# A change to a kernel

A Trainium2 kernel in raw Bass for eight cores. Each change is traced through the code before it is run; then its result is given, and at the end why.

## The inputs

From the reference program:

~~~python
kernel_name = 'mk_seq_postln_d1_jaxref_4096_993f40'
def setup_inputs(seed: int = 0):
    np.random.seed(seed)
    _w = jnp.asarray
    def _L0_attn_setup():
        import jax, jax.numpy as jnp
        import numpy as np
        import math
        HIDDEN = 4096
        N_HEADS = 32
        N_KV_HEADS = 8
        HEAD_DIM = HIDDEN // N_HEADS
        GROUPS = N_HEADS // N_KV_HEADS
        ROPE_THETA = 10000.0
        TOKEN_BUDGET = 128
        INIT_BUDGET = 128
        RECENT_BUDGET = 128
        CHUNK = 16
        B, S = (1, 2048)
        def _rotate_half(x):
            x1, x2 = jnp.split(x, 2, axis=-1)
            return jnp.concatenate([-x2, x1], axis=-1)
        def _rope(seq_len, dtype):
            inv_freq = 1.0 / ROPE_THETA ** (jnp.arange(0, HEAD_DIM, 2, dtype=jnp.float32) / HEAD_DIM)
            freqs = jnp.arange(seq_len, dtype=jnp.float32)[:, None] * inv_freq[None, :]
            emb = jnp.concatenate([freqs, freqs], axis=-1)
            return (jnp.cos(emb).astype(dtype), jnp.sin(emb).astype(dtype))
        key = jax.random.key(seed)
        ks = jax.random.split(key, 5)
        sc = 0.02
        return {'hidden_states': jax.random.normal(ks[0], (B, S, HIDDEN), dtype=jnp.float32), 'wq': jax.random.normal(ks[1], (N_HEADS * HEAD_DIM, HIDDEN), dtype=jnp.float32) * sc, 'wk': jax.random.normal(ks[2], (N_KV_HEADS * HEAD_DIM, HIDDEN), dtype=jnp.float32) * sc, 'wv': jax.random.normal(ks[3], (N_KV_HEADS * HEAD_DIM, HIDDEN), dtype=jnp.float32) * sc, 'wo': jax.random.normal(ks[4], (HIDDEN, N_HEADS * HEAD_DIM), dtype=jnp.float32) * sc}
    _L0_attn_in = _L0_attn_setup()
    def _L0_ffn_setup():
        import jax, jax.numpy as jnp
        import numpy as np
        BATCH, SEQ, D = (2, 2048, 4096)
        K, TOPK, RANK = (64, 16, 16)
        ALPHA = 32.0
        SCALING = ALPHA / RANK
        key = jax.random.key(seed)
        k1, k2, k3, k4 = jax.random.split(key, 4)
        x = jax.random.normal(k1, (BATCH, SEQ, D), dtype=jnp.float32)
        A = jax.random.normal(k2, (K, RANK, D), dtype=jnp.float32) * 0.02
        B = jax.random.normal(k3, (K, D, RANK), dtype=jnp.float32) * 0.02
        Wr = jax.random.normal(k4, (K, D), dtype=jnp.float32) * 0.02
        return {'x': x, 'A': A, 'B': B, 'Wr': Wr}
    _L0_ffn_in = _L0_ffn_setup()
    _d = {
        "L0_attn_hidden_states": _L0_attn_in["hidden_states"],
        "L0_attn_wq": _L0_attn_in["wq"],
        "L0_attn_wk": _L0_attn_in["wk"],
        "L0_attn_wv": _L0_attn_in["wv"],
        "L0_attn_wo": _L0_attn_in["wo"],
        "L0_ffn_A": _L0_ffn_in["A"],
        "L0_ffn_B": _L0_ffn_in["B"],
        "L0_ffn_Wr": _L0_ffn_in["Wr"],
    }
    _x0 = _d["L0_attn_hidden_states"]
    _d["L0_attn_hidden_states"] = jax.random.normal(jax.random.fold_in(jax.random.key(seed), 1), (4, 2048, 4096), dtype=_x0.dtype)
    del _x0
    return _d
~~~

## The kernel

This version passes the check below. Parts that the changes do not touch are left out, as marked.

~~~python
import numpy as np
import contextlib
import concourse.bass as bass
import concourse.mybir as mybir
from concourse.bass_utils import run_bass_kernel_spmd
F32 = mybir.dt.float32
BF16 = mybir.dt.bfloat16
AF = mybir.ActivationFunctionType
ALU = mybir.AluOpType
AX = mybir.AxisListType
NEG = -1e30
D = 4096
HD = 128
NH = 32
NKV = 8
S = 2048
NUNIT = 8
OWN = 1024
SCALE = 1.0 / float(np.sqrt(HD))
ORDER = [7, 0, 6, 1, 5, 2, 4, 3]
NSTEP = NH * NUNIT
def _unit(n):
    return ORDER[n % NUNIT]
def _halves(i):
    return [min(1024, 256 * (i + 1) - 1024 * a) for a in range(1 if i < 4 else 2)]
def _mids(i):
    if i == 0:
        return []
    return [(0, 2 * i)] if i <= 4 else [(0, 8), (8, 2 * i - 8)]
def _sums(counts):
    return [0] + np.cumsum(counts).tolist()
HALF = _sums([len(_halves(_unit(n))) for n in range(NSTEP)])
MULT = _sums([len(_mids(_unit(n))) for n in range(NSTEP)])
MASKED = _sums([1 if _unit(n) else 0 for n in range(NSTEP)])
def _items(q):
    return [("K", 0)] + [("Q", 0)] * (q % 2) + [("K", 1)] + [("V", x) for x in range(4)]
ITEMS = [(q, kind, x) for q in range(4) for kind, x in _items(q)]
NFIRST = len(ITEMS)
FIRST_ROPES = [item for item in ITEMS if item[1] != "V"]
FIRST_BANK = {("K", 0): 0, ("K", 1): 1, ("Q", 0): 2, ("V", 0): 4, ("V", 1): 5, ("V", 2): 6, ("V", 3): 7}
def _jobs():
    jobs = []
    for g in range(NKV):
        if g > 1:
            jobs += [("K", g, q, 6 * g) for q in range(4)]
        if g > 0:
            jobs += [("V", g, q, 6 * g + 1) for q in range(4)]
        for x in range(4):
            if g or x:
                jobs += [("Q", 4 * g + x, hf, 6 * g + 2 + x) for hf in range(2)]
    return jobs
JOBS = _jobs()
ROPES = [len(FIRST_ROPES) + k for k in _sums([1 if kind != "V" else 0 for kind, g, x, b in JOBS])]
VALS = _sums([1 if kind == "V" else 0 for kind, g, x, b in JOBS])
NBLOCK = 48
RING = [b for b in range(4, NBLOCK) if b != 6]
BLOCK_END = {b: j for j, (kind, g, x, b) in enumerate(JOBS)}
Q_READY = {g: ROPES[j + 1] for j, (kind, g, x, b) in enumerate(JOBS) if kind == "Q" and x == 1}
Q_READY[0] = len(FIRST_ROPES)
PER_HEAD = [4, 3, 3, 3] + [4] * (NH - 4)
def _count(kind):
    return 128 if kind == "V" else 32
FEED_SHARE = {7: 5.0, 0: 1.7, 6: 4.2, 1: 2.5, 5: 3.8, 2: 2.9, 4: 3.4, 3: 3.3}
def _plan():
# ... lines 65 to 69 left out
    for n in range(NSTEP + 3):
        row = [0, 0]
        if n < NSTEP:
            jobs_here = PER_HEAD[n // NUNIT]
            for p in range(2):
# ... lines 75 to 83 left out
                if j == len(JOBS) and not tail and ends[j - 1] < (n, p):
                    rots[j - 1] = (n, p)
                    row[p] += 1
                    tail = True
        feed.append(row)
    return feed, ends, rots
FEED, JOB_END, ROT_AT = _plan()
LAST_JOB = JOB_END[len(JOBS) - 1][0]
NSPILL = 28
PART_FROM = 241
def _part_plan():
# ... lines 95 to 98 left out
    for n in slots:
        for p in range(2):
            target += FEED_SHARE[_unit(n)] / total / 2
            upto = min(NUNIT * NSPILL, int(round(target * NUNIT * NSPILL)))
            for k in range(done, upto):
                if k % NSPILL == NSPILL - 1:
                    ends[k // NSPILL] = (n, p)
            feed[n][p] = upto - done
            done = upto
    return feed, ends
PART_FEED, PART_END = _part_plan()
def _jobs_at(table, n, p, kinds):
    return [j for j in range(len(JOBS)) if table[j] == (n, p) and JOBS[j][0] in kinds]
def _transposes():
    order = [("x", u, g) for u in (0, 1) for g in range(4)]
    for u in range(NUNIT):
        order += [("x", u + 2, g) for g in range(4) if u + 2 < NUNIT]
        if u:
            order.append(("h", u - 1, 0))
    order.append(("h", NUNIT - 1, 0))
    return {key: k for k, key in enumerate(order)}
TT = _transposes()
class Tensors:
    pass
def _drams(nc):
    t = Tensors()
    din = lambda n, sh, dt=F32: nc.dram_tensor(n, sh, dt, kind="ExternalInput").ap()
    t.xo = din("xo", [OWN, D])
    t.xk = din("xk", [4, 128, 32 * 512])
    t.wall = din("wall", [NBLOCK, 128, 32 * 128])
    t.wop = din("wop", [32, 128, 8 * 512])
    t.ap = din("ap", [8, 128, 4 * 1024])
    t.wrp = din("wrp", [128, 32 * 64])
    t.bp = din("bp", [8, 128, D])
    t.cosp = din("cosp", [HD, S])
    t.sinp = din("sinp", [HD, S])
    t.cneg0 = din("cneg0", [128, 128], BF16)
    t.cneg = din("cneg", [128, 128], BF16)
    t.tri = din("tri", [128, 128], BF16)
    t.initm = din("initm", [128, 128], BF16)
    t.ident = din("ident", [128, 128], BF16)
    t.rotPT = din("rotPT", [128, 128], BF16)
    t.y = nc.dram_tensor("y", [OWN, D], F32, kind="ExternalOutput").ap()
    t.oscr = nc.dram_tensor("oscr", [128, NUNIT, NH, 128], BF16, kind="Internal").ap()
    t.x1scr = nc.dram_tensor("x1scr", [OWN, D], F32, kind="Internal").ap()
    t.abscr = nc.dram_tensor("abscr", [16, 128, D], BF16, kind="Internal").ap()
    return t
def _allocate(nc, t):
    keep = contextlib.ExitStack()
    sb = lambda n, sh, dt: keep.enter_context(nc.sbuf_tensor(n, sh, dt))
    t.identb = sb("identb", [128, 128], BF16)
    with contextlib.ExitStack() as s:
        sb = lambda n, sh, dt: s.enter_context(nc.sbuf_tensor(n, sh, dt))
# ... lines 152 to 154 left out
        with contextlib.ExitStack() as a:
            a.enter_context(nc.sbuf_tensor("V0skip", [128, 16, 130], BF16))
            t.wq1b = a.enter_context(nc.sbuf_tensor("wq1b", [128, 16 * 128], BF16))
        t.V = [sb(f"V{j}", [128, 16, 130], BF16) for j in range(2)]
        t.Q = [sb(f"Q{j}", [128, OWN], BF16) for j in range(2)]
        with contextlib.ExitStack() as a:
            t.wq1a = a.enter_context(nc.sbuf_tensor("wq1a", [128, 16 * 128], BF16))
# ... lines 162 to 164 left out
        with contextlib.ExitStack() as a:
            t.wq0 = a.enter_context(nc.sbuf_tensor("wq0", [128, 32 * 128], BF16))
            t.wk1 = a.enter_context(nc.sbuf_tensor("wk1", [128, 32 * 128], BF16))
# ... lines 168 to 184 left out
    with contextlib.ExitStack() as s:
        t.pS = [s.enter_context(nc.psum_tensor(f"pS{j}", [128, 1024], F32)) for j in range(2)]
        t.pp = [s.enter_context(nc.psum_tensor(f"pp{j}", [128, 512], F32)) for j in range(2)]
        t.po = [s.enter_context(nc.psum_tensor(f"po{j}", [128, 512], F32)) for j in range(2)]
    with contextlib.ExitStack() as s:
        t.ps = [s.enter_context(nc.psum_tensor(f"ps{j}", [128, 512], F32)) for j in range(8)]
    with contextlib.ExitStack() as s:
        sb = lambda n, sh, dt: s.enter_context(nc.sbuf_tensor(n, sh, dt))
        with contextlib.ExitStack() as a:
            t.OTr = a.enter_context(nc.sbuf_tensor("OTr", [128, NUNIT, NH, 128], BF16))
        with contextlib.ExitStack() as a:
            t.A = [a.enter_context(nc.sbuf_tensor(f"A{j}", [128, 4 * 1024], BF16)) for j in range(8)]
        t.Y = [sb(f"Y{j}", [128, D], F32) for j in range(4)]
        with contextlib.ExitStack() as a:
            t.wo = [a.enter_context(nc.sbuf_tensor(f"wo{j}", [128, 8 * 512], BF16)) for j in range(4)]
        t.B = [sb(f"B{j}", [128, D], BF16) for j in range(4)]
        with contextlib.ExitStack() as a:
            t.part = [a.enter_context(nc.sbuf_tensor(f"part{j}", [128, 512], F32)) for j in range(NUNIT)]
        t.xz = [sb(f"xz{j}", [128, D], F32) for j in range(2)]
        t.z = [sb(f"z{j}", [128, D], BF16) for j in range(NUNIT)]
        t.hgT = [sb(f"hgT{j}", [128, 1024], BF16) for j in range(4)]
        t.wr = sb("wr", [128, 32 * 64], BF16)
        t.bns = sb("bns", [128, 8, 6], F32)
        t.mv = [sb(f"mv{j}", [128, 2], F32) for j in range(2)]
        t.sd = [sb(f"sd{j}", [128, 1], F32) for j in range(2)]
        t.eps = sb("eps", [128, 1], F32)
        t.rstd = [sb(f"rstd{j}", [128, 1], F32) for j in range(2)]
        t.nmr = [sb(f"nmr{j}", [128, 1], F32) for j in range(2)]
        t.R = sb("R", [128, 64], F32)
        t.rep = sb("rep", [128, 64], F32)
        t.t8a = sb("t8a", [128, 8], F32)
        t.t8b = sb("t8b", [128, 8], F32)
        t.ngmr = sb("ngmr", [128, 1], F32)
        t.ee = sb("ee", [128, 64], F32)
        t.g0 = sb("g0", [128, 64], F32)
        t.zg = sb("zg", [128, 1], F32)
        t.rzg = sb("rzg", [128, 1], F32)
        t.G = sb("G", [128, 64], F32)
    t.hg = [t.z[u][:, 0:1024] for u in range(NUNIT)]
    t.hT = [t.hgT[u][:] if u < 4 else t.z[u][:, 1024:2048] for u in range(NUNIT)]
    t.Bp = t.B + t.z[0:4]
    t.yb = [t.Y[u % 4] if u < 6 else t.xz[u % 2] for u in range(NUNIT)]
    with contextlib.ExitStack() as s:
        t.pb = [s.enter_context(nc.psum_tensor(f"pb{j}", [128, 512], F32)) for j in range(8)]
    with contextlib.ExitStack() as s:
        t.ptt = [s.enter_context(nc.psum_tensor(f"ptt{j}", [128, 1024], BF16)) for j in range(2)]
        with contextlib.ExitStack() as a:
            for j in range(2):
                a.enter_context(nc.psum_tensor(f"pskip{j}", [128, 512], F32))
            t.ph = [a.enter_context(nc.psum_tensor(f"ph{j}", [128, 1024], F32)) for j in range(2)]
    keep.close()
SEMS = (
    ["const", "bar", "ones", "cast"]
    + [f"w_in{j}{a}" for j in range(5) for a in "ab"] + [f"xk_in{j}" for j in range(32)] + ["st_mm", "v0_ev"]
    + ["p_mm", "kb_ok", "rot_mm", "m1_ok", "m2_ok", "rope_ok", "v_ev"]
    + ["s_mm", "cm_ok", "t8_ok", "ngm_ok", "m01_ok", "wm_ok", "exp_ok", "p_ok",
       "wn_ok", "n_ok", "pt_in0", "pt_in1", "av_mm", "rz_ok", "o_ev", "ot_tr", "o_out"]
    + [f"ot_in{u}" for u in range(NUNIT)] + ["wp_mm", "wp_ev", "xz_in0", "xz_in1", "wr_in"] + [f"wo_in{j}" for j in range(4)]
    + ["wo_mm", "pc_mm", "w7_mm", "zd_ok", "za_ok"]
    + ["res_ok", "bn_ok", "mv_ok", "eps_ok", "sd_ok", "rstd_ok", "nmr_ok", "x1b_ok", "x1f_ok", "x1_out", "tt_mm", "tt_ev"]
    + [f"a_in{j}" for j in range(8)] + [f"b_in{j}" for j in range(8)] + ["r_mm", "a_mm"]
    + ["rcp_ok", "ga_ok", "gn_ok", "gr_ok", "gb_ok", "ge_ok", "g0_ok", "gz_ok", "g_ok", "hg_ok"]
    + ["b_mm", "zz_ok", "y_ok"] + [f"y_in{j}" for j in range(6)] + [f"y_out{j}" for j in range(4)]
)
CONST_DMAS = 8
def _arrive(eng, s, stage):
    eng.nop().then_inc(s["bar"], 1)
    eng.wait_ge(s["bar"], 5 * stage)
def pe_rotate(te, t, s, r, bank):
    te.wait_ge(s["kb_ok"], r + 1)
    te.matmul(bank[:], t.rotb[:], t.kb[:], start=True, stop=True).then_inc(s["rot_mm"], 1)
def _own(t, x, ch):
    return t.X[:, 2 * x:2 * x + 2, ch, :].rearrange("p a (b c) -> p a b c", c=256)[:, :, :, 128:256]
def pe_start(te, t, s):
    for q in range(4):
        for k in range(8):
            te.wait_ge(s[f"xk_in{8 * q + k}"], 16)
            for kind, x in _items(q):
# ... lines 263 to 283 left out
                if k == 7:
                    ins.then_inc(s["st_mm"], 1)
        for r, item in enumerate(FIRST_ROPES):
            if item[0] == q:
                pe_rotate(te, t, s, r, t.ps[FIRST_BANK[item[1:]]])
def pe_projection(te, t, s):
    for j, (kind, g, x, blk) in enumerate(JOBS):
        bank = t.pp[j % 2]
        place = RING.index(blk) if blk != 3 else 0
# ... lines 293 to 339 left out
def pe_scores(te, t, s, n):
# ... lines 341 to 343 left out
    if n % NUNIT == 0:
        te.wait_ge(s["rope_ok"], Q_READY[h])
    for a, width in enumerate(_halves(i)):
        k = HALF[n] + a
        ps = t.pS[k % 2]
# ... lines 349 to 361 left out
def pe_output(te, t, s, n):
    i, h = _unit(n), n // NUNIT
    te.wait_ge(s[f"pt_in{n % 2}"], 16 * (n // 2 + 1))
    if n % 32 == 0 and n > 0:
        te.wait_ge(s["v_ev"], 4 * (h // 4))
        te.wait_ge(s["ones"], 2)
    if n > 1:
        te.wait_ge(s["o_ev"], n - 1)
    for kt in range(2 * (i + 1)):
        ins = te.matmul(t.po[n % 2][:, 0:129], t.PT[n % 2][:, kt, :],
                        t.V[(h // 4) % 2][:, kt, 0:129], start=(kt == 0), stop=(kt == 2 * i + 1))
    ins.then_inc(s["av_mm"], 1)
def pe_program(te, t, s):
# ... lines 375 to 411 left out
    for u in range(NUNIT):
        te.wait_ge(s["zd_ok" if u % 2 == 0 else "za_ok"], (28 if u % 2 == 0 else 20) + u // 2 + 1)
        for hh in range(NH):
# ... lines 415 to 418 left out
            if hh % 8 == 7 and u in (5, 7):
                if hh == 31:
                    ins.then_inc(s["w7_mm"], 1)
                pe_x1t(te, t, s, (u - 5) // 2, hh // 8)
            elif hh == 31:
                ins.then_inc(s["w7_mm"], 1)
    te.wait_ge(s["wr_in"], 16)
    for u in range(NUNIT):
# ... lines 427 to 431 left out
        for ch in range(32):
            if ch % 8 == 0:
                te.wait_ge(s["tt_ev"], TT["x", u, ch // 8] + 1)
            if u == 0 and ch % 4 == 0:
                te.wait_ge(s[f"a_in{ch // 4}"], 16)
            xt = t.z[u][:, ch * 128:(ch + 1) * 128]
            ar = t.A[ch // 4][:, (ch % 4) * 1024:(ch % 4 + 1) * 1024]
            ins = te.matmul(t.pb[2 + u % 2][:, 0:64], xt, t.wr[:, ch * 64:(ch + 1) * 64],
                            start=(ch == 0), stop=(ch == 31))
            if ch == 31:
                ins.then_inc(s["r_mm"], 1)
            for hf in range(2):
                ins = te.matmul(t.ph[u % 2][:, hf * 512:(hf + 1) * 512], xt, ar[:, hf * 512:(hf + 1) * 512],
                                start=(ch == 0), stop=(ch == 31))
            if ch == 31:
                ins.then_inc(s["a_mm"], 1)
            if ch % 8 == 7 and u + 2 < NUNIT:
                pe_x1t(te, t, s, u + 2, ch // 8)
        if u:
            pe_ht(te, t, s, u - 1)
    for u in range(NUNIT):
        te.wait_ge(s["tt_ev"], TT["h", u, 0] + 1)
        for dt in range(8):
            k = 8 * u + dt
            if k < 2:
                te.wait_ge(s["rcp_ok"], 7 + k)
            elif k < 6:
                te.wait_ge(s["hg_ok"], 7 + (k - 2) // 2)
            else:
                te.wait_ge(s["zz_ok"], k - 5)
            for kr in range(8):
                if k == 0:
                    te.wait_ge(s[f"b_in{kr}"], 16)
                ins = te.matmul(t.pb[2 + k % 6][:], t.hT[u][:, kr * 128:(kr + 1) * 128],
                                t.Bp[kr][:, dt * 512:(dt + 1) * 512], start=(kr == 0), stop=(kr == 7))
            ins.then_inc(s["b_mm"], 1)
            if k == 3:
                pe_ht(te, t, s, NUNIT - 1)
    _arrive(te, s, 2)
def pe_bank(te, t, s, use):
    if use < 2:
        te.wait_ge(s["za_ok"], 24 + use + 1)
    else:
        te.wait_ge(s["tt_ev"], use - 1)
    return t.ptt[use % 2]
def pe_x1t(te, t, s, u, g):
    te.wait_ge(s["x1b_ok"], u + 1)
    bank = pe_bank(te, t, s, TT["x", u, g])
    for k in range(8):
        ins = te.transpose(bank[:, k * 128:(k + 1) * 128], t.z[u][:, (8 * g + k) * 128:(8 * g + k + 1) * 128],
                           t.identb[:])
    ins.then_inc(s["tt_mm"], 1)
def pe_ht(te, t, s, u):
    te.wait_ge(s["hg_ok"], u + 1)
    bank = pe_bank(te, t, s, TT["h", u, 0])
    for k in range(8):
        ins = te.transpose(bank[:, k * 128:(k + 1) * 128], t.hg[u][:, k * 128:(k + 1) * 128], t.identb[:])
    ins.then_inc(s["tt_mm"], 1)
def _own_tokens(table, hf):
    return table[:].rearrange("p (b c) -> p b c", c=256)[:, 4 * hf:4 * hf + 4, 128:256]
def dve_rope(v, t, s, r, kind, g, x, bank, early):
    if kind == "K":
# ... lines 494 to 513 left out
def dve_choose(v, t, s, n):
    i = _unit(n)
    nch = 16 * (i + 1)
    for a, width in enumerate(_halves(i)):
        v.wait_ge(s["s_mm"], HALF[n] + a + 1)
        v.tensor_reduce(t.Cm[:, a * 64:a * 64 + width // 16],
# ... lines 520 to 532 left out
def dve_inverse(v, t, s, n):
    v.wait_ge(s["av_mm"], n + 1)
    if n > 1:
        v.wait_ge(s["o_ev"], n - 1)
    v.reciprocal(t.rz[n % 2][:], t.po[n % 2][:, 128:129]).then_inc(s["rz_ok"], 1)
def dve_mask(v, t, s, n):
    i = _unit(n)
    e = t.E[n % 2]
    v.wait_ge(s["m01_ok"], MASKED[n + 1])
    for kt0, nt in _mids(i):
        v.wait_ge(s["exp_ok"], HALF[n] + 1 if kt0 + nt <= 8 else HALF[n + 1])
        part = e[:, kt0 * 128:(kt0 + nt) * 128].rearrange("p (c k) -> p c k", k=16)
        v.tensor_tensor(part, part, t.M01[:, kt0 * 8:(kt0 + nt) * 8].to_broadcast([128, nt * 8, 16]),
                        ALU.mult).then_inc(s["p_ok"], 1)
def dve_program(v, t, s):
    v.memset(t.V[0][:, :, 128:129], 1.0).then_inc(s["ones"], 1)
    v.wait_ge(s["const"], 16 * CONST_DMAS)
    for r, (q, kind, x) in enumerate(FIRST_ROPES):
        dve_rope(v, t, s, r, kind, x if kind == "K" else 0, q if kind == "K" else q // 2,
                 t.ps[FIRST_BANK[kind, x]], True)
# ... lines 553 to 567 left out
    _arrive(v, s, 1)
    v.memset(t.eps[:], 1e-5).then_inc(s["eps_ok"], 1)
    for u in range(NUNIT):
        v.wait_ge(s["wo_mm"], u + 1)
        v.tensor_tensor(t.z[u][:, 0:512], t.pb[u][:], t.part[u][:], ALU.add).then_inc(s["zd_ok"], 1)
    for dt in range(1, 7):
        for u in range(0, NUNIT, 2):
            v.wait_ge(s["wo_mm"], 8 * dt + u + 1)
            v.tensor_copy(t.z[u][:, dt * 512:(dt + 1) * 512], t.pb[u][:]).then_inc(s["zd_ok"], 1)
    for u in range(4):
        dve_norm1(v, t, s, u)
    for u in range(NUNIT):
        dve_gates(v, t, s, u)
        if u + 4 < NUNIT:
            dve_norm1(v, t, s, u + 4)
    for u in range(NUNIT):
        dve_norm2(v, t, s, u)
    _arrive(v, s, 2)
def dve_stats(v, t, s, k):
    v.wait_ge(s["bn_ok"], 8 * (k + 1))
    v.bn_aggr(t.mv[k % 2][:], t.bns[:].rearrange("p a b -> p (a b)")).then_inc(s["mv_ok"], 1)
    v.wait_ge(s["sd_ok"], k + 1)
    v.reciprocal(t.rstd[k % 2][:], t.sd[k % 2][:]).then_inc(s["rstd_ok"], 1)
    v.wait_ge(s["rstd_ok"], k + 1)
    v.tensor_scalar(t.nmr[k % 2][:], t.mv[k % 2][:, 0:1], t.rstd[k % 2][:, 0:1], -1.0,
                    ALU.mult, ALU.mult).then_inc(s["nmr_ok"], 1)
def dve_norm1(v, t, s, u):
    xz = t.xz[u % 2]
    v.wait_ge(s["za_ok"], 24 + u + 1)
    v.wait_ge(s[f"xz_in{u % 2}"], 16 * (u // 2 + 1))
    v.tensor_tensor(xz[:], xz[:], t.z[u][:], ALU.add).then_inc(s["res_ok"], 1)
    v.wait_ge(s["res_ok"], u + 1)
    if u:
        v.wait_ge(s["mv_ok"], u)
    for c in range(8):
        v.bn_stats(t.bns[:, c, :], xz[:, c * 512:(c + 1) * 512]).then_inc(s["bn_ok"], 1)
    if u >= 2:
        v.wait_ge(s["x1f_ok"], u - 1)
    dve_stats(v, t, s, u)
def dve_gates(v, t, s, u):
    v.wait_ge(s["r_mm"], u + 1)
    v.tensor_copy(t.R[:], t.pb[2 + u % 2][:, 0:64]).then_inc(s["rcp_ok"], 1)
    v.wait_ge(s["rcp_ok"], u + 1)
    v.max(out=t.t8a[:], in_=t.R[:]).then_inc(s["ga_ok"], 1)
    v.wait_ge(s["ga_ok"], u + 1)
    v.tensor_scalar(t.ngmr[:], t.t8a[:, 0:1], -1.0, None, ALU.mult).then_inc(s["gn_ok"], 1)
    v.match_replace(out=t.rep[:], in_to_replace=t.t8a[:], in_values=t.R[:], imm_value=NEG).then_inc(s["gr_ok"], 1)
    v.wait_ge(s["gr_ok"], u + 1)
    v.max(out=t.t8b[:], in_=t.rep[:]).then_inc(s["gb_ok"], 1)
    v.wait_ge(s["gb_ok"], u + 1)
    v.wait_ge(s["ge_ok"], u + 1)
    v.scalar_tensor_tensor(t.g0[:], t.R[:], t.t8b[:, 7:8], t.ee[:], ALU.is_ge, ALU.mult,
                           accum_out=t.zg[:, 0:1]).then_inc(s["g0_ok"], 1)
    v.wait_ge(s["g0_ok"], u + 1)
    v.reciprocal(t.rzg[:], t.zg[:]).then_inc(s["gz_ok"], 1)
    v.wait_ge(s["gz_ok"], u + 1)
    v.tensor_scalar(t.G[:], t.g0[:], t.rzg[:, 0:1], 2.0, ALU.mult, ALU.mult).then_inc(s["g_ok"], 1)
    v.wait_ge(s["g_ok"], u + 1)
    v.wait_ge(s["a_mm"], u + 1)
    v.tensor_tensor(t.hg[u].rearrange("p (k r) -> p k r", r=16),
                    t.ph[u % 2][:].rearrange("p (k r) -> p k r", r=16),
                    t.G[:].to_broadcast([128, 64, 16]), ALU.mult).then_inc(s["hg_ok"], 1)
def dve_norm2(v, t, s, u):
    y = t.yb[u]
    if u < 6:
        v.wait_ge(s[f"y_in{u}"], 16)
    else:
        v.wait_ge(s["x1f_ok"], u + 1)
    v.wait_ge(s["mv_ok"], NUNIT + u)
    for dt in range(8):
        k = 8 * u + dt
        part = y[:, dt * 512:(dt + 1) * 512]
        v.wait_ge(s["b_mm"], k + 1)
        v.tensor_tensor(part, t.pb[2 + k % 6][:], part, ALU.add).then_inc(s["zz_ok"], 1)
        v.wait_ge(s["zz_ok"], k + 1)
        v.bn_stats(t.bns[:, dt, :], part).then_inc(s["bn_ok"], 1)
    if u < 2:
        v.wait_ge(s["x1f_ok"], 7 + u)
    else:
        v.wait_ge(s["y_ok"], u - 1)
    dve_stats(v, t, s, NUNIT + u)
def act_projected(sc, t, s, j):
    kind, g, x, blk = JOBS[j]
    sc.wait_ge(s["p_mm"], j + 1)
    if kind == "V":
        if g >= 2 and x == 0:
            sc.wait_ge(s["av_mm"], 32 * (g - 1))
        sc.copy(t.V[g % 2][:, 4 * x:4 * x + 4, 0:128],
                t.pp[j % 2][:].rearrange("p (b c) -> p b c", c=128)).then_inc(s["v_ev"], 1)
    else:
        act_half(sc, t, s, ROPES[j], t.pp[j % 2])
def act_half(sc, t, s, r, bank):
    if r:
        sc.wait_ge(s["rot_mm"], r)
        sc.wait_ge(s["m1_ok"], r)
    sc.copy(t.kb[:], bank[:]).then_inc(s["kb_ok"], 1)
def act_partial(sc, t, s, u):
    sc.wait_ge(s["wp_mm"], u + 1)
    sc.copy(t.part[u][:], t.pp[(len(JOBS) + u) % 2][:]).then_inc(s["wp_ev"], 1)
def act_exp(sc, t, s, n):
    i = _unit(n)
    sc.wait_ge(s["ngm_ok"], n + 1)
    if n >= 2:
        sc.wait_ge(s[f"pt_in{n % 2}"], 16 * (n // 2))
    for a, width in enumerate(_halves(i)):
        sc.activation(t.E[n % 2][:, a * 1024:a * 1024 + width], t.pS[(HALF[n] + a) % 2][:, 0:width], AF.Exp,
                      bias=t.ngm[n % 2][:, 0:1], scale=SCALE).then_inc(s["exp_ok"], 1)
def act_output(sc, t, s, n):
    i, hh = _unit(n), n // NUNIT
    sc.wait_ge(s["rz_ok"], n + 1)
    if n % 8 == 0 and hh:
        sc.wait_ge(s["ot_tr"], 16 * hh)
    sc.activation(t.Osb[:, i * 128:(i + 1) * 128], t.po[n % 2][:, 0:128], AF.Copy,
                  scale=t.rz[n % 2][:, 0:1]).then_inc(s["o_ev"], 1)
def act_program(sc, t, s):
    for k, (q, kind, x) in enumerate(ITEMS):
        sc.wait_ge(s["st_mm"], k + 1)
        if kind == "V":
# ... lines 686 to 692 left out
            act_partial(sc, t, s, u)
        if n < NSTEP:
            act_exp(sc, t, s, n)
        for j in _jobs_at(JOB_END, n, 1, "KVQ"):
            act_projected(sc, t, s, j)
        for u in [u for u in range(NUNIT) if PART_END[u] == (n, 1)]:
            act_partial(sc, t, s, u)
        if 2 <= n < NSTEP + 2:
            act_output(sc, t, s, n - 2)
    sc.wait_ge(s["o_ev"], NSTEP)
    _arrive(sc, s, 1)
    for dt in range(1, 7):
        for u in range(1, NUNIT, 2):
            sc.wait_ge(s["wo_mm"], 8 * dt + u + 1)
            sc.copy(t.z[u][:, dt * 512:(dt + 1) * 512], t.pb[u][:]).then_inc(s["za_ok"], 1)
    sc.wait_ge(s["eps_ok"], 1)
    for u in range(3):
        act_last(sc, t, s, u)
    act_norm_b(sc, t, s, 0)
    act_norm_f(sc, t, s, 0)
    act_last(sc, t, s, 3)
    act_norm_b(sc, t, s, 1)
    act_norm_f(sc, t, s, 1)
    act_last(sc, t, s, 4)
    for g in range(4):
        act_x1t(sc, t, s, 0, g)
    act_last(sc, t, s, 5)
    act_last(sc, t, s, 6)
    act_norm_b(sc, t, s, 2)
    act_norm_f(sc, t, s, 2)
    for g in range(4):
        act_x1t(sc, t, s, 1, g)
    act_last(sc, t, s, 7)
    for u in range(NUNIT):
        for g in range(4):
            if u + 2 < NUNIT:
                act_x1t(sc, t, s, u + 2, g)
            if g == 1 and u + 3 < NUNIT:
                act_norm_b(sc, t, s, u + 3)
            if g == 2 and u + 3 < NUNIT:
                act_norm_f(sc, t, s, u + 3)
        if u:
            act_ht(sc, t, s, u - 1)
        sc.wait_ge(s["gn_ok"], u + 1)
        if u:
            sc.wait_ge(s["g0_ok"], u)
        sc.activation(t.ee[:], t.R[:], AF.Exp, bias=t.ngmr[:, 0:1]).then_inc(s["ge_ok"], 1)
    act_ht(sc, t, s, NUNIT - 1)
    for u in range(NUNIT):
        k = NUNIT + u
        act_sd(sc, t, s, k)
        sc.wait_ge(s["nmr_ok"], k + 1)
        sc.activation(t.yb[u][:], t.yb[u][:], AF.Identity, bias=t.nmr[k % 2][:, 0:1],
                      scale=t.rstd[k % 2][:, 0:1]).then_inc(s["y_ok"], 1)
    _arrive(sc, s, 2)
def act_last(sc, t, s, u):
    sc.wait_ge(s["w7_mm"], u + 1)
    sc.copy(t.z[u][:, 7 * 512:8 * 512], t.pb[u][:]).then_inc(s["za_ok"], 1)
def act_sd(sc, t, s, k):
    sc.wait_ge(s["mv_ok"], k + 1)
    sc.activation(t.sd[k % 2][:], t.mv[k % 2][:, 1:2], AF.Sqrt, bias=t.eps[:, 0:1]).then_inc(s["sd_ok"], 1)
def act_norm_b(sc, t, s, u):
    act_sd(sc, t, s, u)
    sc.wait_ge(s["nmr_ok"], u + 1)
    sc.activation(t.z[u][:], t.xz[u % 2][:], AF.Identity, bias=t.nmr[u % 2][:, 0:1],
                  scale=t.rstd[u % 2][:, 0:1]).then_inc(s["x1b_ok"], 1)
def act_norm_f(sc, t, s, u):
    sc.wait_ge(s["x1b_ok"], u + 1)
    sc.activation(t.xz[u % 2][:], t.xz[u % 2][:], AF.Identity, bias=t.nmr[u % 2][:, 0:1],
                  scale=t.rstd[u % 2][:, 0:1]).then_inc(s["x1f_ok"], 1)
def act_x1t(sc, t, s, u, g):
    use = TT["x", u, g]
    sc.wait_ge(s["tt_mm"], use + 1)
    sc.copy(t.z[u][:, g * 1024:(g + 1) * 1024], t.ptt[use % 2][:]).then_inc(s["tt_ev"], 1)
def act_ht(sc, t, s, u):
    use = TT["h", u, 0]
    sc.wait_ge(s["tt_mm"], use + 1)
    sc.copy(t.hT[u], t.ptt[use % 2][:]).then_inc(s["tt_ev"], 1)
def pool_half(gp, t, s, blk, dst, sem, a):
    gp.dma_start(out=dst, in_=t.wall[blk, :, a * 2048:(a + 1) * 2048]).then_inc(s[f"w_in{sem}" + "ab"[a]], 16)
def pool_quarter(gp, t, s, place, a):
    blk = RING[place]
    if place >= 2:
        gp.wait_ge(s["p_mm"], BLOCK_END[RING[place - 2]] + 1)
    else:
        gp.wait_ge(s["st_mm"], NFIRST)
    gp.dma_start(out=t.wb[place % 2][:, a * 1024:(a + 1) * 1024],
                 in_=t.wall[blk, :, a * 1024:(a + 1) * 1024]).then_inc(s[f"w_in{place % 2}" + "ab"[a // 2]], 16)
def pool_x(gp, t, s, tq, ks):
    for k in ks:
        gp.dma_start(out=t.X[:, tq, 4 * k:4 * k + 4, :],
                     in_=t.xk[tq, :, 2048 * k:2048 * (k + 1)]).then_inc(s[f"xk_in{8 * tq + k}"], 16)
# ... lines 785 to 797 left out
def pool_m1(gp, t, s, j):
    kind, g, x, blk = JOBS[j]
    r = ROPES[j]
    gp.wait_ge(s["kb_ok"], r + 1)
    if r:
        gp.wait_ge(s["rope_ok"], r)
    if kind == "K":
        gp.tensor_tensor(t.m1[:], t.kb[:], t.cosb[:, x * 512:(x + 1) * 512], ALU.mult).then_inc(s["m1_ok"], 1)
    else:
        shape = lambda a: a[:].rearrange("p (b c) -> p b c", c=128)
        gp.tensor_tensor(shape(t.m1), shape(t.kb), _own_tokens(t.cosb, x), ALU.mult).then_inc(s["m1_ok"], 1)
def pool_program(gp, t, s):
# ... lines 810 to 823 left out
    for n in range(NSTEP + 3):
# ... lines 825 to 831 left out
        if n >= 8 and n % 3 == 2 and (n - 8) // 3 < 64:
            k, c = (n - 8) // 12, (n - 8) // 3 % 4
            src = t.ap[k] if k < 8 else t.bp[k - 8]
            gp.dma_start(out=t.abscr[k, 32 * c:32 * c + 32], in_=src[32 * c:32 * c + 32]).then_inc(s["cast"], 16)
        if n < NSTEP and _unit(n):
            pool_near(gp, t, s, n)
# ... lines 838 to 849 left out
def pool_wo(gp, t, s, k):
    gp.dma_start(out=t.wo[k % 4][:], in_=t.wop[k]).then_inc(s[f"wo_in{k % 4}"], 16)
def sp_program(sp, t, s):
    for dst, src in ((t.identb, t.ident), (t.rotb, t.rotPT), (t.cosb, t.cosp), (t.sinb, t.sinp),
                     (t.cneg0b, t.cneg0), (t.cnegb, t.cneg), (t.trib, t.tri), (t.initb, t.initm)):
        sp.dma_start(out=dst[:], in_=src).then_inc(s["const"], 16)
# ... lines 856 to 861 left out
            hh = n // 8 - 1
            sp.wait_ge(s["ot_tr"], 16 * (hh + 1))
            sp.dma_start(out=t.oscr[:, :, hh, :], in_=t.OT[:]).then_inc(s["o_out"], 16)
        if n == LAST_JOB + 1:
            sp.wait_ge(s["o_out"], 16 * NSPILL)
            sp.wait_ge(s["p_mm"], len(JOBS))
        if LAST_JOB < n <= LAST_JOB + NUNIT:
            u = n - LAST_JOB - 1
            sp.dma_start(out=t.OTr[:, u, 0:NSPILL, :], in_=t.oscr[:, u, 0:NSPILL, :]).then_inc(s[f"ot_in{u}"], 16)
    sp.wait_ge(s["ot_tr"], 16 * NH)
    _arrive(sp, s, 1)
    for u in (1, 0):
        if u == 0:
            sp.wait_ge(s["zd_ok"], 8)
        sp.dma_start(out=t.xz[u][:], in_=t.xo[u * 128:(u + 1) * 128, :]).then_inc(s[f"xz_in{u}"], 16)
    sp.wait_ge(s["cast"], 16 * 64)
    for u in range(NUNIT):
        sp.wait_ge(s["w7_mm"], u + 1)
        sp.dma_start(out=t.A[u][:], in_=t.abscr[u]).then_inc(s[f"a_in{u}"], 16)
        if u == 2:
            sp_x1(sp, t, s, 0)
        if u == 4:
            sp_x1(sp, t, s, 1)
        if u == 7:
            sp_x1(sp, t, s, 2)
    for k in range(4):
        sp.dma_start(out=t.Bp[k][:], in_=t.abscr[8 + k]).then_inc(s[f"b_in{k}"], 16)
    for u in range(3, 6):
        sp_x1(sp, t, s, u)
        if u > 3:
            sp_b(sp, t, s, u)
    sp_b(sp, t, s, 6)
    sp_b(sp, t, s, 7)
    sp.wait_ge(s["a_mm"], NUNIT)
    for u in range(4):
        sp_resid(sp, t, s, u)
    for u in range(NUNIT):
        sp.wait_ge(s["y_ok"], u + 1)
        sp.dma_start(out=t.y[u * 128:(u + 1) * 128, :], in_=t.yb[u][:]).then_inc(s[f"y_out{u % 4}"], 16)
        if u < 2:
            sp.wait_ge(s[f"y_out{u}"], 16)
            sp_resid(sp, t, s, u + 4)
    for r in range(4):
        sp.wait_ge(s[f"y_out{r}"], 32)
    _arrive(sp, s, 2)
def sp_weights(sp, t, s, n):
    i = _unit(n)
    if i == 0:
        sp.wait_ge(s["exp_ok"], HALF[n + 1])
    else:
        sp.wait_ge(s["n_ok"], MASKED[n + 1])
        sp.wait_ge(s["p_ok"], MULT[n + 1])
    if n >= 2:
        sp.wait_ge(s["av_mm"], n - 1)
    sp.dma_start_transpose(out=t.PT[n % 2][:, 0:2 * (i + 1), :],
                           in_=t.E[n % 2][:, 0:256 * (i + 1)]).then_inc(s[f"pt_in{n % 2}"], 16)
def sp_head(sp, t, s, hh):
    sp.wait_ge(s["o_ev"], 8 * (hh + 1))
    if hh >= NSPILL:
        sp.wait_ge(s["p_mm"], len(JOBS))
        sp.dma_start_transpose(out=t.OTr[:, :, hh, :], in_=t.Osb[:]).then_inc(s["ot_tr"], 16)
    else:
        if hh:
            sp.wait_ge(s["o_out"], 16 * hh)
        sp.dma_start_transpose(out=t.OT[:], in_=t.Osb[:]).then_inc(s["ot_tr"], 16)
def sp_x1(sp, t, s, u):
    sp.wait_ge(s["x1f_ok"], u + 1)
    sp.dma_start(out=t.x1scr[u * 128:(u + 1) * 128, :], in_=t.xz[u % 2][:]).then_inc(s["x1_out"], 16)
    sp.wait_ge(s["x1_out"], 16 * (u + 1))
    sp.dma_start(out=t.xz[u % 2][:], in_=t.xo[(u + 2) * 128:(u + 3) * 128, :]).then_inc(s[f"xz_in{u % 2}"], 16)
def sp_b(sp, t, s, k):
    sp.wait_ge(s["tt_mm"], TT["h", k - 4, 0] + 1)
    sp.dma_start(out=t.Bp[k][:], in_=t.abscr[8 + k]).then_inc(s[f"b_in{k}"], 16)
def sp_resid(sp, t, s, u):
    sp.dma_start(out=t.yb[u][:], in_=t.x1scr[u * 128:(u + 1) * 128, :]).then_inc(s[f"y_in{u}"], 16)
def build(nc):
    t = _drams(nc)
    _allocate(nc, t)
    with contextlib.ExitStack() as es:
        s = {name: es.enter_context(nc.semaphore(name)) for name in SEMS}
        with nc.Block() as block:
            block.tensor(lambda te: pe_program(te, t, s))
            block.vector(lambda v: dve_program(v, t, s))
            block.scalar(lambda sc: act_program(sc, t, s))
            block.gpsimd(lambda gp: pool_program(gp, t, s))
            block.sync(lambda sp: sp_program(sp, t, s))
def _weight_blocks(wq, wk, wv):
    blocks = []
    for g in range(NKV):
        blocks += [wk[g * 128:(g + 1) * 128], wv[g * 128:(g + 1) * 128]]
        blocks += [wq[(4 * g + x) * 128:(4 * g + x + 1) * 128] for x in range(4)]
    a = np.stack(blocks).reshape(NBLOCK, 128, 32, 128)
    return np.ascontiguousarray(a.transpose(0, 3, 2, 1)).reshape(NBLOCK, 128, 32 * 128)
def host_inputs(inputs):
    import ml_dtypes
# ... lines 957 to 979 left out
    for c in range(8):
# ... lines 981 to 991 left out
        initm[:, (8 if par == 0 else 0):(16 if par == 0 else 8)] = 1.0
        in_maps.append({
            "xo": np.ascontiguousarray(xb[rows]), "xk": xk, "wall": wall, "wop": wop,
            "ap": ap, "wrp": wrp, "bp": bp,
            "cosp": np.ascontiguousarray(cos_t[pos].T),
# ... lines 997 to 1001 left out
        })
        metas.append((b, rows))
    return in_maps, metas
_CACHE = {}
def get_nc():
    if "nc" not in _CACHE:
        nc = bass.Bass("TRN2", target_bir_lowering=False)
        build(nc)
        _CACHE["nc"] = nc
    return _CACHE["nc"]
def kernel(**inputs):
    nc = get_nc()
    in_maps, metas = host_inputs(inputs)
    res = run_bass_kernel_spmd(nc, in_maps, core_ids=list(range(8)))
    out = np.zeros((4, S, D), np.float32)
    for c in range(8):
        b, rows = metas[c]
        out[b, rows] = np.asarray(res.results[c]["y"], dtype=np.float32)
    return out
~~~

## The check

Each version is built for the chip and then run in the instruction-level simulator with its race detector on. The run must end, and the outputs must be finite and agree with the reference within bounds. A version can fail by a data race, a semaphore race, a deadlock, NaN or inf, wrong values, a read of memory that it has not written, or a refusal by the build. The simulator fills memory that was never written with NaN and refuses most reads of bytes that still belong to an earlier tile.

## Change 1, to the kernel above

~~~diff
--- before.py
+++ after.py
@@ -112,12 +112,15 @@
 def _transposes():
     order = [("x", u, g) for u in (0, 1) for g in range(4)]
     for u in range(NUNIT):
-        order += [("x", u + 2, g) for g in range(4) if u + 2 < NUNIT]
-        if u:
-            order.append(("h", u - 1, 0))
+        for g in range(4):
+            if g == 3 and u:
+                order.append(("h", u - 1, 0))
+            if u + 2 < NUNIT:
+                order.append(("x", u + 2, g))
     order.append(("h", NUNIT - 1, 0))
     return {key: k for k, key in enumerate(order)}
 TT = _transposes()
+LAST = [6, 7, 0, 1, 2, 3, 4, 5]
 class Tensors:
     pass
 def _drams(nc):
@@ -208,8 +211,8 @@
         t.mv = [sb(f"mv{j}", [128, 2], F32) for j in range(2)]
         t.sd = [sb(f"sd{j}", [128, 1], F32) for j in range(2)]
         t.eps = sb("eps", [128, 1], F32)
-        t.rstd = [sb(f"rstd{j}", [128, 1], F32) for j in range(2)]
-        t.nmr = [sb(f"nmr{j}", [128, 1], F32) for j in range(2)]
+        t.rstd = [sb(f"rstd{j}", [128, 1], F32) for j in range(NUNIT + 2)]
+        t.nmr = [sb(f"nmr{j}", [128, 1], F32) for j in range(NUNIT + 2)]
         t.R = sb("R", [128, 64], F32)
         t.rep = sb("rep", [128, 64], F32)
         t.t8a = sb("t8a", [128, 8], F32)
@@ -223,7 +226,7 @@
     t.hg = [t.z[u][:, 0:1024] for u in range(NUNIT)]
     t.hT = [t.hgT[u][:] if u < 4 else t.z[u][:, 1024:2048] for u in range(NUNIT)]
     t.Bp = t.B + t.z[0:4]
-    t.yb = [t.Y[u % 4] if u < 6 else t.xz[u % 2] for u in range(NUNIT)]
+    t.yb = t.Y + t.xz + t.xz
     with contextlib.ExitStack() as s:
         t.pb = [s.enter_context(nc.psum_tensor(f"pb{j}", [128, 512], F32)) for j in range(8)]
     with contextlib.ExitStack() as s:
@@ -241,7 +244,7 @@
        "wn_ok", "n_ok", "pt_in0", "pt_in1", "av_mm", "rz_ok", "o_ev", "ot_tr", "o_out"]
     + [f"ot_in{u}" for u in range(NUNIT)] + ["wp_mm", "wp_ev", "xz_in0", "xz_in1", "wr_in"] + [f"wo_in{j}" for j in range(4)]
     + ["wo_mm", "pc_mm", "w7_mm", "zd_ok", "za_ok"]
-    + ["res_ok", "bn_ok", "mv_ok", "eps_ok", "sd_ok", "rstd_ok", "nmr_ok", "x1b_ok", "x1f_ok", "x1_out", "tt_mm", "tt_ev"]
+    + ["res_ok", "bn_ok", "mv_ok", "eps_ok", "sd_ok", "rstd_ok", "nmr_ok", "x1b_ok", "x1f_ok", "x1_out0", "x1_out1", "tt_mm", "tt_ev"]
     + [f"a_in{j}" for j in range(8)] + [f"b_in{j}" for j in range(8)] + ["r_mm", "a_mm"]
     + ["rcp_ok", "ga_ok", "gn_ok", "gr_ok", "gb_ok", "ge_ok", "g0_ok", "gz_ok", "g_ok", "hg_ok"]
     + ["b_mm", "zz_ok", "y_ok"] + [f"y_in{j}" for j in range(6)] + [f"y_out{j}" for j in range(4)]
@@ -445,14 +448,14 @@
                                 start=(ch == 0), stop=(ch == 31))
             if ch == 31:
                 ins.then_inc(s["a_mm"], 1)
+            if ch == 31 and u:
+                pe_ht(te, t, s, u - 1)
             if ch % 8 == 7 and u + 2 < NUNIT:
                 pe_x1t(te, t, s, u + 2, ch // 8)
-        if u:
-            pe_ht(te, t, s, u - 1)
-    for u in range(NUNIT):
+    for p, u in enumerate(LAST):
         te.wait_ge(s["tt_ev"], TT["h", u, 0] + 1)
         for dt in range(8):
-            k = 8 * u + dt
+            k = 8 * p + dt
             if k < 2:
                 te.wait_ge(s["rcp_ok"], 7 + k)
             elif k < 6:
@@ -583,13 +586,20 @@
     for u in range(NUNIT):
         dve_norm2(v, t, s, u)
     _arrive(v, s, 2)
+def _slot(k):
+    return k if k < NUNIT else NUNIT + k % 2
 def dve_stats(v, t, s, k):
     v.wait_ge(s["bn_ok"], 8 * (k + 1))
+    if k >= 2:
+        v.wait_ge(s["nmr_ok"], k - 1)
+        v.wait_ge(s["sd_ok"], k - 1)
     v.bn_aggr(t.mv[k % 2][:], t.bns[:].rearrange("p a b -> p (a b)")).then_inc(s["mv_ok"], 1)
     v.wait_ge(s["sd_ok"], k + 1)
-    v.reciprocal(t.rstd[k % 2][:], t.sd[k % 2][:]).then_inc(s["rstd_ok"], 1)
+    if k >= NUNIT + 2:
+        v.wait_ge(s["y_ok"], k - NUNIT - 1)
+    v.reciprocal(t.rstd[_slot(k)][:], t.sd[k % 2][:]).then_inc(s["rstd_ok"], 1)
     v.wait_ge(s["rstd_ok"], k + 1)
-    v.tensor_scalar(t.nmr[k % 2][:], t.mv[k % 2][:, 0:1], t.rstd[k % 2][:, 0:1], -1.0,
+    v.tensor_scalar(t.nmr[_slot(k)][:], t.mv[k % 2][:, 0:1], t.rstd[_slot(k)][:, 0:1], -1.0,
                     ALU.mult, ALU.mult).then_inc(s["nmr_ok"], 1)
 def dve_norm1(v, t, s, u):
     xz = t.xz[u % 2]
@@ -601,8 +611,6 @@
         v.wait_ge(s["mv_ok"], u)
     for c in range(8):
         v.bn_stats(t.bns[:, c, :], xz[:, c * 512:(c + 1) * 512]).then_inc(s["bn_ok"], 1)
-    if u >= 2:
-        v.wait_ge(s["x1f_ok"], u - 1)
     dve_stats(v, t, s, u)
 def dve_gates(v, t, s, u):
     v.wait_ge(s["r_mm"], u + 1)
@@ -627,25 +635,18 @@
     v.tensor_tensor(t.hg[u].rearrange("p (k r) -> p k r", r=16),
                     t.ph[u % 2][:].rearrange("p (k r) -> p k r", r=16),
                     t.G[:].to_broadcast([128, 64, 16]), ALU.mult).then_inc(s["hg_ok"], 1)
-def dve_norm2(v, t, s, u):
-    y = t.yb[u]
-    if u < 6:
-        v.wait_ge(s[f"y_in{u}"], 16)
-    else:
-        v.wait_ge(s["x1f_ok"], u + 1)
-    v.wait_ge(s["mv_ok"], NUNIT + u)
+def dve_norm2(v, t, s, p):
+    y = t.yb[LAST[p]]
+    v.wait_ge(s["x1f_ok"], p + 1)
+    v.wait_ge(s["mv_ok"], NUNIT + p)
     for dt in range(8):
-        k = 8 * u + dt
+        k = 8 * p + dt
         part = y[:, dt * 512:(dt + 1) * 512]
         v.wait_ge(s["b_mm"], k + 1)
         v.tensor_tensor(part, t.pb[2 + k % 6][:], part, ALU.add).then_inc(s["zz_ok"], 1)
         v.wait_ge(s["zz_ok"], k + 1)
         v.bn_stats(t.bns[:, dt, :], part).then_inc(s["bn_ok"], 1)
-    if u < 2:
-        v.wait_ge(s["x1f_ok"], 7 + u)
-    else:
-        v.wait_ge(s["y_ok"], u - 1)
-    dve_stats(v, t, s, NUNIT + u)
+    dve_stats(v, t, s, NUNIT + p)
 def act_projected(sc, t, s, j):
     kind, g, x, blk = JOBS[j]
     sc.wait_ge(s["p_mm"], j + 1)
@@ -706,60 +707,67 @@
             sc.wait_ge(s["wo_mm"], 8 * dt + u + 1)
             sc.copy(t.z[u][:, dt * 512:(dt + 1) * 512], t.pb[u][:]).then_inc(s["za_ok"], 1)
     sc.wait_ge(s["eps_ok"], 1)
-    for u in range(3):
-        act_last(sc, t, s, u)
+    act_last(sc, t, s, 0)
+    act_last(sc, t, s, 1)
     act_norm_b(sc, t, s, 0)
-    act_norm_f(sc, t, s, 0)
+    act_last(sc, t, s, 2)
+    act_norm_b(sc, t, s, 1)
     act_last(sc, t, s, 3)
-    act_norm_b(sc, t, s, 1)
-    act_norm_f(sc, t, s, 1)
     act_last(sc, t, s, 4)
     for g in range(4):
         act_x1t(sc, t, s, 0, g)
     act_last(sc, t, s, 5)
+    act_norm_b(sc, t, s, 2)
     act_last(sc, t, s, 6)
-    act_norm_b(sc, t, s, 2)
-    act_norm_f(sc, t, s, 2)
     for g in range(4):
         act_x1t(sc, t, s, 1, g)
     act_last(sc, t, s, 7)
     for u in range(NUNIT):
         for g in range(4):
+            if g == 3 and u:
+                act_ht(sc, t, s, u - 1)
             if u + 2 < NUNIT:
                 act_x1t(sc, t, s, u + 2, g)
             if g == 1 and u + 3 < NUNIT:
                 act_norm_b(sc, t, s, u + 3)
-            if g == 2 and u + 3 < NUNIT:
-                act_norm_f(sc, t, s, u + 3)
-        if u:
-            act_ht(sc, t, s, u - 1)
+        if u >= 3 and u + 3 > NUNIT:
+            act_norm_f(sc, t, s, u - 6)
         sc.wait_ge(s["gn_ok"], u + 1)
         if u:
             sc.wait_ge(s["g0_ok"], u)
         sc.activation(t.ee[:], t.R[:], AF.Exp, bias=t.ngmr[:, 0:1]).then_inc(s["ge_ok"], 1)
     act_ht(sc, t, s, NUNIT - 1)
-    for u in range(NUNIT):
-        k = NUNIT + u
+    for p in range(NUNIT):
+        k = NUNIT + p
+        y = t.yb[LAST[p]]
+        if p + 2 < NUNIT:
+            act_norm_f(sc, t, s, p + 2)
         act_sd(sc, t, s, k)
         sc.wait_ge(s["nmr_ok"], k + 1)
-        sc.activation(t.yb[u][:], t.yb[u][:], AF.Identity, bias=t.nmr[k % 2][:, 0:1],
-                      scale=t.rstd[k % 2][:, 0:1]).then_inc(s["y_ok"], 1)
+        sc.activation(y[:], y[:], AF.Identity, bias=t.nmr[_slot(k)][:, 0:1],
+                      scale=t.rstd[_slot(k)][:, 0:1]).then_inc(s["y_ok"], 1)
     _arrive(sc, s, 2)
 def act_last(sc, t, s, u):
     sc.wait_ge(s["w7_mm"], u + 1)
     sc.copy(t.z[u][:, 7 * 512:8 * 512], t.pb[u][:]).then_inc(s["za_ok"], 1)
 def act_sd(sc, t, s, k):
     sc.wait_ge(s["mv_ok"], k + 1)
+    if k >= 2:
+        sc.wait_ge(s["rstd_ok"], k - 1)
     sc.activation(t.sd[k % 2][:], t.mv[k % 2][:, 1:2], AF.Sqrt, bias=t.eps[:, 0:1]).then_inc(s["sd_ok"], 1)
 def act_norm_b(sc, t, s, u):
     act_sd(sc, t, s, u)
     sc.wait_ge(s["nmr_ok"], u + 1)
-    sc.activation(t.z[u][:], t.xz[u % 2][:], AF.Identity, bias=t.nmr[u % 2][:, 0:1],
-                  scale=t.rstd[u % 2][:, 0:1]).then_inc(s["x1b_ok"], 1)
-def act_norm_f(sc, t, s, u):
-    sc.wait_ge(s["x1b_ok"], u + 1)
-    sc.activation(t.xz[u % 2][:], t.xz[u % 2][:], AF.Identity, bias=t.nmr[u % 2][:, 0:1],
-                  scale=t.rstd[u % 2][:, 0:1]).then_inc(s["x1f_ok"], 1)
+    sc.activation(t.z[u][:], t.xz[u % 2][:], AF.Identity, bias=t.nmr[u][:, 0:1],
+                  scale=t.rstd[u][:, 0:1]).then_inc(s["x1b_ok"], 1)
+def act_norm_f(sc, t, s, p):
+    u = LAST[p]
+    if p < 2:
+        sc.wait_ge(s["x1b_ok"], u + 1)
+    else:
+        sc.wait_ge(s[f"y_in{u}"], 16)
+    sc.activation(t.yb[u][:], t.yb[u][:], AF.Identity, bias=t.nmr[u][:, 0:1],
+                  scale=t.rstd[u][:, 0:1]).then_inc(s["x1f_ok"], 1)
 def act_x1t(sc, t, s, u, g):
     use = TT["x", u, g]
     sc.wait_ge(s["tt_mm"], use + 1)
@@ -875,32 +883,41 @@
             sp.wait_ge(s["zd_ok"], 8)
         sp.dma_start(out=t.xz[u][:], in_=t.xo[u * 128:(u + 1) * 128, :]).then_inc(s[f"xz_in{u}"], 16)
     sp.wait_ge(s["cast"], 16 * 64)
-    for u in range(NUNIT):
-        sp.wait_ge(s["w7_mm"], u + 1)
-        sp.dma_start(out=t.A[u][:], in_=t.abscr[u]).then_inc(s[f"a_in{u}"], 16)
-        if u == 2:
-            sp_x1(sp, t, s, 0)
-        if u == 4:
-            sp_x1(sp, t, s, 1)
-        if u == 7:
-            sp_x1(sp, t, s, 2)
-    for k in range(4):
+    sp_a(sp, t, s, 0)
+    sp_out(sp, t, s, 0)
+    sp_a(sp, t, s, 1)
+    sp_out(sp, t, s, 1)
+    sp_a(sp, t, s, 2)
+    sp_in(sp, t, s, 2)
+    sp_a(sp, t, s, 3)
+    sp_in(sp, t, s, 3)
+    sp_a(sp, t, s, 4)
+    sp_out(sp, t, s, 2)
+    sp_a(sp, t, s, 5)
+    sp_in(sp, t, s, 4)
+    sp_out(sp, t, s, 3)
+    sp_a(sp, t, s, 6)
+    sp_in(sp, t, s, 5)
+    sp_a(sp, t, s, 7)
+    for k in range(2):
         sp.dma_start(out=t.Bp[k][:], in_=t.abscr[8 + k]).then_inc(s[f"b_in{k}"], 16)
-    for u in range(3, 6):
-        sp_x1(sp, t, s, u)
-        if u > 3:
-            sp_b(sp, t, s, u)
-    sp_b(sp, t, s, 6)
-    sp_b(sp, t, s, 7)
+    sp_out(sp, t, s, 4)
+    sp_in(sp, t, s, 6)
+    sp_out(sp, t, s, 5)
+    sp_in(sp, t, s, 7)
+    for k in range(2, 4):
+        sp.dma_start(out=t.Bp[k][:], in_=t.abscr[8 + k]).then_inc(s[f"b_in{k}"], 16)
+    for k in range(4, 8):
+        sp_b(sp, t, s, k)
     sp.wait_ge(s["a_mm"], NUNIT)
     for u in range(4):
         sp_resid(sp, t, s, u)
-    for u in range(NUNIT):
-        sp.wait_ge(s["y_ok"], u + 1)
-        sp.dma_start(out=t.y[u * 128:(u + 1) * 128, :], in_=t.yb[u][:]).then_inc(s[f"y_out{u % 4}"], 16)
-        if u < 2:
-            sp.wait_ge(s[f"y_out{u}"], 16)
-            sp_resid(sp, t, s, u + 4)
+    for p, u in enumerate(LAST):
+        sp.wait_ge(s["y_ok"], p + 1)
+        sp.dma_start(out=t.y[u * 128:(u + 1) * 128, :], in_=t.yb[u][:]).then_inc(s[f"y_out{p % 4}"], 16)
+        if p < 2:
+            sp.wait_ge(s[f"y_out{p}"], 16)
+            sp_resid(sp, t, s, p + 4)
     for r in range(4):
         sp.wait_ge(s[f"y_out{r}"], 32)
     _arrive(sp, s, 2)
@@ -924,11 +941,16 @@
         if hh:
             sp.wait_ge(s["o_out"], 16 * hh)
         sp.dma_start_transpose(out=t.OT[:], in_=t.Osb[:]).then_inc(s["ot_tr"], 16)
-def sp_x1(sp, t, s, u):
-    sp.wait_ge(s["x1f_ok"], u + 1)
-    sp.dma_start(out=t.x1scr[u * 128:(u + 1) * 128, :], in_=t.xz[u % 2][:]).then_inc(s["x1_out"], 16)
-    sp.wait_ge(s["x1_out"], 16 * (u + 1))
-    sp.dma_start(out=t.xz[u % 2][:], in_=t.xo[(u + 2) * 128:(u + 3) * 128, :]).then_inc(s[f"xz_in{u % 2}"], 16)
+def sp_a(sp, t, s, u):
+    sp.wait_ge(s["w7_mm"], u + 1)
+    sp.dma_start(out=t.A[u][:], in_=t.abscr[u]).then_inc(s[f"a_in{u}"], 16)
+def sp_out(sp, t, s, u):
+    sp.wait_ge(s["res_ok"], u + 1)
+    sp.dma_start(out=t.x1scr[u * 128:(u + 1) * 128, :], in_=t.xz[u % 2][:]).then_inc(s[f"x1_out{u % 2}"], 16)
+def sp_in(sp, t, s, u):
+    sp.wait_ge(s[f"x1_out{u % 2}"], 16 * (u // 2))
+    sp.wait_ge(s["x1b_ok"], u - 1)
+    sp.dma_start(out=t.xz[u % 2][:], in_=t.xo[u * 128:(u + 1) * 128, :]).then_inc(s[f"xz_in{u % 2}"], 16)
 def sp_b(sp, t, s, k):
     sp.wait_ge(s["tt_mm"], TT["h", k - 4, 0] + 1)
     sp.dma_start(out=t.Bp[k][:], in_=t.abscr[8 + k]).then_inc(s[f"b_in{k}"], 16)
~~~

### Trace

1. Hunks in order.
 - `_transposes`: for u ≥ 1, "h" u-1 now precedes the fourth "x" of u+2. `LAST` is new.
 - `rstd`, `nmr`: 2 to 10 tiles each.
 - `t.yb = t.Y + t.xz + t.xz`.
 - `x1_out` is split into `x1_out0/1`.
 - PE: `pe_ht(u-1)` at ch 31, before `pe_x1t`; the last phase goes by `LAST`.
 - DVE: `_slot`, new waits in `dve_stats`, `x1f_ok` wait gone from `dve_norm1`, `dve_norm2` by p.
 - ACT: new order; `act_norm_f` moved and conditioned; `act_sd` waits `rstd_ok`.
 - SP: `sp_x1` becomes `sp_out`/`sp_in`; `sp_a` added.

2. Transpose order. PE's main loop at u=1 issues x(3,0), x(3,1), x(3,2), then at ch 31 h0, then x(3,3). ACT at u=1 runs x(3,0), x(3,1), `act_norm_b(4)`, x(3,2), h0, x(3,3). The table gives uses 12,13,14,15,16 for these. At u=0 there is no h: uses 8 to 11. At u=6 and 7 only h5 and h6 remain, and h7 is issued at k=3 of the last phase. Three orders agree, so each `tt_ev` count names the right evacuation.

3. Does `pe_ht(u-1)` at ch 31 hang? It waits `hg_ok` ≥ u. `dve_gates(u-1)` needs `ge_ok` ≥ u, which ACT issues at the end of its trip u-1, and r_mm, a_mm of unit u-1. Before it DVE runs `dve_norm1(u+2)` for u=2 to 5, whose `sd_ok` comes from `act_norm_b(u+2)` in ACT trip u-1 at g=1. All precede PE's ch 31 of trip u. No cycle there.

4. Space. A/Y 65536, wo/B 32768, xz 32768, z 65536, hgT 8192, wr 4096: 208896 bytes. Small tiles: identb 256, bns 192, five 64-wide F32 tiles 1280, t8 64; the other 29 tiles cost at most 928 even at 32 bytes each. Total about 211616, below about 208 KiB. It fits. Semaphores rise by one to about 148, below the 256 on the core, of which some are reserved.

5. Statistics reuse. `bn_aggr` for k overwrites mv[k%2]; the old readers are nmr k-2 and the Sqrt k-2. The waits `nmr_ok` ≥ k-1 and `sd_ok` ≥ k-1 cover exactly them (k=2: 1 and 1). ACT overwrites sd[k%2] after `rstd_ok` ≥ k-1, so reciprocal k-2 has read it. Slots 0 to 7 are written once. k=10 reuses slot 8 after `y_ok` ≥ 1, the last reader of k=8; k=15 reuses slot 9 after `y_ok` ≥ 6, covering k=13. The removed `x1f_ok` wait guarded two-deep rstd/nmr, which no longer recur in the first norm.

6. xz slots. `sp_out(u)` copies after `res_ok` ≥ u+1, so x1scr now holds the unnormalised sum. `sp_in(u)` overwrites xz[u%2] after `x1_out{u%2}` ≥ 16*(u//2) and `x1b_ok` ≥ u-1. u=2: x1_out0 ≥ 16 (unit 0), x1b 1. u=5: x1_out1 ≥ 32 (1, 3), x1b 4. u=7: 48 (1, 3, 5), x1b 6. bn_stats of u-2 is ordered through nmr before x1b. Each out is issued only after the preceding in of its parity has waited for the earlier total, so no two stores share a pending count.

7. Could SP hang? a2, in2 needs `act_norm_b(0)`, which follows `act_last(1)`: w7 ≥ 2. in3 needs norm_b(1), after `act_last(2)`. out2 needs DVE norm1(2): za 27, xz_in0 32, available. in4 needs norm_b(2), after `act_last(5)`, w7 6; PE's unit-5 transposes wait for x1b ≥ 1, not for norm_b(2). a6 comes before in5. in5 needs norm_b(3), which ACT reaches after x(2,1), issued by PE at ch 15 of u=0; that uses a_in0 to a_in3. a7 stands behind in5, while PE needs a_in7 only at ch 28. It closes. in6 needs x1b 5 (ACT trip 1), out5 res 6 (after gates(1)), in7 x1b 6 (trip 2): each lies ahead of `dve_norm1(6)` and `(7)`, which wait on them.

8. Banks. With `act_norm_b(2)` moved between last 5 and last 6, does router or down work reach a bank too early? `pe_x1t(1,3)` is use 7 and waits `tt_ev` ≥ 6, that is x(1,1), which ACT runs after last 6; so u=0's pb2, pb4, pb5 are drained. Use 10 waits `tt_ev` ≥ 9, x(2,0), after last 7; so pb3, pb6, pb7 are free for u=1. For u ≥ 2, `pe_ht(u-2)` at ch 31 of trip u-1 waits `hg_ok` ≥ u-1, covering ph and R reads. Left-out lines of `pe_program` are not needed for this.

9. Residual source. Units 6 and 7 stay in xz0, xz1: ACT trip 6 runs `act_norm_f(0)`, waiting x1b 7, trip 7 `act_norm_f(1)`, waiting x1b 8. No `sp_out` exists for them, so no DMA reads those bytes. `x1f_ok` reaches 2. Units 0 to 3 return by `sp_resid` into Y0 to Y3, which overlie A; `a_mm` ≥ 8 precedes. Their x1scr stores have landed: in6 waited x1_out0 ≥ 48, in7 x1_out1 ≥ 48. Same for units 4 and 5.

10. Does anything read a reload before it lands? `act_norm_f(2)` waits y_in0, normalises with nmr[0], rstd[0] and raises `x1f_ok` to 3; `dve_norm2(2)` waits 3. p=6 is unit 4: yb[4] is xz0, last used for unit 6. SP waits `y_ok` ≥ 1 and y_out0 ≥ 16 before `sp_resid(4)`; ACT reaches `act_norm_f(6)` at p=4. p=7, unit 5, xz1, likewise with y_out1. y_out0 receives its second 16 only after that wait; the final 32 needs both stores for every r.

11. Last phase. PE p=0 takes u=6: hT is z6[:,1024:2048], evacuated by h6 in ACT trip 7. k=0,1 use pb2, pb3 after rcp 7, 8; k=2,3 after hg 7, k=4,5 after hg 8. At k=3 `pe_ht(7)` is issued, needed at p=1. ACT's `act_ht(7)` precedes its wait on y_in0, so PE is not held. `sp_b(4..7)` overwrite z0 to z3 after h0 to h3 were transposed; hT of units 0 to 3 lives in hgT. z6, z7 are untouched. DVE p=0 needs x1f 1 and mv 8, both earlier. bns reuse is behind `mv_ok` ≥ 8+p.

12. Values: (sum − mean)·rstd is the same expression after reloading, and row mapping u is kept in `t.y[u*128...]`. No printed line still uses `x1_out`; lines left out of `sp_program` and the pool code cannot be checked for it.

13. Weighing. No fault followed from any step. The riskiest new access is the reload of unit 4 into xz0, closed by `sp.wait_ge(s[f"y_out{p}"], 16)` with ACT's wait on y_in4; next is in5 ahead of a7, closed by PE needing a_in7 only at ch 28. The forecast is a pass.

Verdict before the run: it passes the check (chance of passing: 88 in 100).

### Result

The version passed the check. It also gave the right result on a Trainium2 chip.

## Why change 1 passed

A near version failed with a semaphore race:

~~~text
SemaphoreRace: SP (I-27417) waits for semaphore $203 x1_out >= 16, which can be met by SP (I-27410) (incremented it to 16) and also by SP (I-27414) (incremented it to 32): on hardware the wait may pass after either.
~~~

From that version to this one:

~~~diff
--- before.py
+++ after.py
@@ -245,5 +245,5 @@
     + [f"ot_in{u}" for u in range(NUNIT)] + ["wp_mm", "wp_ev", "xz_in0", "xz_in1", "wr_in"] + [f"wo_in{j}" for j in range(4)]
     + ["wo_mm", "pc_mm", "w7_mm", "zd_ok", "za_ok"]
-    + ["res_ok", "bn_ok", "mv_ok", "eps_ok", "sd_ok", "rstd_ok", "nmr_ok", "x1b_ok", "x1f_ok", "x1_out", "tt_mm", "tt_ev"]
+    + ["res_ok", "bn_ok", "mv_ok", "eps_ok", "sd_ok", "rstd_ok", "nmr_ok", "x1b_ok", "x1f_ok", "x1_out0", "x1_out1", "tt_mm", "tt_ev"]
     + [f"a_in{j}" for j in range(8)] + [f"b_in{j}" for j in range(8)] + ["r_mm", "a_mm"]
     + ["rcp_ok", "ga_ok", "gn_ok", "gr_ok", "gb_ok", "ge_ok", "g0_ok", "gz_ok", "g_ok", "hg_ok"]
@@ -947,7 +947,7 @@
 def sp_out(sp, t, s, u):
     sp.wait_ge(s["res_ok"], u + 1)
-    sp.dma_start(out=t.x1scr[u * 128:(u + 1) * 128, :], in_=t.xz[u % 2][:]).then_inc(s["x1_out"], 16)
+    sp.dma_start(out=t.x1scr[u * 128:(u + 1) * 128, :], in_=t.xz[u % 2][:]).then_inc(s[f"x1_out{u % 2}"], 16)
 def sp_in(sp, t, s, u):
-    sp.wait_ge(s["x1_out"], 16 * (u - 1))
+    sp.wait_ge(s[f"x1_out{u % 2}"], 16 * (u // 2))
     sp.wait_ge(s["x1b_ok"], u - 1)
     sp.dma_start(out=t.xz[u % 2][:], in_=t.xo[u * 128:(u + 1) * 128, :]).then_inc(s[f"xz_in{u % 2}"], 16)
~~~

The place that could most easily have broken is the reload of an xz slot while its unnormalised sum is still being stored. After the change, `sp_out(0)` and `sp_out(1)` are both issued before the first `sp_in`, so two stores can be in flight when `sp_in(2)` waits.

In the near version both stores raised the one semaphore `x1_out`, and `sp_in(2)` waited for `x1_out` >= 16. The message reports exactly that: the wait "can be met by" the increment to 16 "and also by" the one to 32. With `16 * (u - 1)` only `sp_in(2)` waits for 16, and only `sp_out(0)` and `sp_out(1)` stand before it in the SP program, so the two increments are the stores of units 0 and 1. The Trainium skill, on its page "DMA: Bandwidth & Descriptors", gives the rule: two DMAs in flight on one semaphore can fill each other's count, so each in-flight slot needs its own. The wait could pass while xz0 was still being read by its store, since nothing orders packets on different DMA engines.

Here `then_inc(s[f"x1_out{u % 2}"], 16)` and `sp.wait_ge(s[f"x1_out{u % 2}"], 16 * (u // 2))` give one semaphore per xz slot. On each, `sp_in(u)` waits for 16 and then for 32 before the next `sp_out` of that parity is issued, and for 48 after the last, so no two stores share a pending count. The old `sp_x1` needed no split because it waited for each store before issuing another.

The trace in hindsight. The forecast was right. Step 6 decided it: it counted the waits per slot and noted that "no two stores share a pending count", which rules out the near version's fault. Step 4 is false in its words "the other 29 tiles cost at most 928". The tiles not yet counted are mv 2, sd 2, eps 1, rstd 10, nmr 10, ngmr, zg and rzg 3, which is 28, so 896 bytes at 32 each; the total still fits under about 208 KiB. Step 12 rested on left-out lines for other uses of `x1_out`; the clean build settles that none remains, since the name is gone from `SEMS`. The passing run and the correct chip result also settle the doubt in step 7 about a hang.

To carry over. When a change lets a second DMA start before the wait on the first, check that each in-flight buffer slot has its own completion semaphore, or that the wait counts every DMA in flight on a shared one, and recount the wait values.
